# A change to a kernel

A Trainium2 kernel in Tile for eight cores. Each change is traced through the code before it is run; then its result is given, and at the end why.

## The inputs

From the reference program:

~~~python
kernel_name = 'mk_conv_seq_d2_conv_nchw512_54bc01'
~~~

The reference program's inputs, by name, type and shape, before any split over the cores:

~~~text
x: bfloat16 [8, 512, 32, 32]
L0_conv_norm_w: bfloat16 [512]
L0_conv_norm_b: bfloat16 [512]
L0_conv_qkv_w: bfloat16 [1536, 512]
L0_conv_qkv_b: bfloat16 [1536]
L0_conv_proj_w: bfloat16 [512, 512]
L0_conv_proj_b: bfloat16 [512]
L1_conv_norm_w: bfloat16 [512]
L1_conv_norm_b: bfloat16 [512]
L1_conv_proj_w: bfloat16 [1536, 512]
L1_conv_proj_b: bfloat16 [1536]
L1_conv_out_w: bfloat16 [512, 512]
L1_conv_out_b: bfloat16 [512]
~~~

## The kernel

This version passes the check below.

~~~python
from contextlib import nullcontext
import concourse.bass as bass
from concourse import mybir
from concourse.libnrt import (
    PhysicalAddress,
    get_dma_mask_from_physical,
    logical_to_physical_core_id,
)
from concourse.kernels import custom_comms
from concourse.masks import make_identity
BF = mybir.dt.bfloat16
F32 = mybir.dt.float32
ALU = mybir.AluOpType
ACTF = mybir.ActivationFunctionType
ET = mybir.EngineType
NK = 4
T = 1024
EPS = 1e-5
RZ_LO, RZ_HI = 1e-30, 1e29
SHIFT = -40.0
CHUNKS = [[(0, 512), (512, 512)], [(0, 512), (512, 256), (768, 256)]]
ORDER = [
    [(0, 0), (1, 0), (0, 1), (1, 1), (0, 2), (0, 3), (1, 2), (1, 3)],
    [(0, 0), (1, 0), (0, 1), (0, 2), (0, 3), (1, 1), (1, 2), (1, 3), (2, 0), (2, 1), (2, 2), (2, 3)],
]
GROUPS = [[(1,), (2, 4), (5, 6), (3, 7)], [(1, 2, 4), (5, 6, 3), (7,)], [(1,), (2, 4), (5, 6), (3,), (7,)]]
NSEM = [0, 4, 7, 12]
NAMES = [
    ("L0_conv_norm_w", "L0_conv_norm_b", "L0_conv_qkv_w", "L0_conv_qkv_b", "L0_conv_proj_w", "L0_conv_proj_b"),
    ("L1_conv_norm_w", "L1_conv_norm_b", "L1_conv_proj_w", "L1_conv_proj_b", "L1_conv_out_w", "L1_conv_out_b"),
]
def input_shard_spec():
    cores = ("core_a", "core_b", "hbm")
    spec = {"x": (cores, None, None, None)}
    for names in NAMES:
        spec[names[2]] = (cores[:2], cores[2])
        spec[names[4]] = (cores[:2], cores[2])
    return spec
OPTIONAL = 1000
class Item:
    def __init__(self, key, fn, cost, ev, earliest, deadline, deps=()):
        self.key, self.fn, self.cost, self.ev = key, fn, cost, ev
        self.earliest, self.deadline, self.deps = earliest, deadline, deps
class Pipe:
    LAT = 0.2
    def __init__(self):
        self.pe = self.dve = self.act = 0.0
        self.bufs = (0.0, 0.0)
        self.s = [0.0] * 3
        self.ready = {}
    def unit(self):
        self.pe = max(self.pe, self.s[0]) + 0.53
        self.act = max(self.act, self.pe + self.LAT) + 0.904
        self.s = self.s[1:] + [self.act + self.LAT]
    def step(self, st, it):
        pe, dve, bufs, ready = st
        start = max([pe, bufs[0]] + [ready.get(d, 0.0) for d in it.deps])
        end = start + it.cost
        dve = max(dve, end + self.LAT) + it.ev
        return end, dve, (bufs[1], dve + 0.1), {**ready, it.key: dve + 0.1}
    def order(self, items):
        keys = {it.key for it in items}
        best = None
        def go(st, left, done):
            nonlocal best
            if best is not None and st[0] >= best[0][0] - 1e-9 and left:
                return
            if not left:
                if best is None or (st[0], st[1]) < (best[0][0], best[0][1]):
                    best = (st, done)
                return
            names = {it.key for it in left}
            cands = [it for it in left if not any(d in names for d in it.deps)]
            cands.sort(key=lambda it: self.step(st, it)[0] - it.cost)
            for it in cands[:4]:
                go(self.step(st, it), [x for x in left if x is not it], done + [it])
        go((self.pe, self.dve, self.bufs, self.ready), list(items), [])
        self.pe, self.dve, self.bufs, self.ready = best[0]
        return best[1]
class LayerWeights:
    pass
def kernel(tc, ins, outs):
    nc = tc.nc
    out = outs[0]
    with (
        tc.sbuf_pool(name="const", bufs=1) as const,
        tc.sbuf_pool(name="work", bufs=1) as work,
        tc.sbuf_pool(name="pp", bufs=20) as pp,
        tc.psum_pool(name="ps_s", bufs=3) as ps_s,
        tc.psum_pool(name="ps_m", bufs=2) as ps_m,
    ):
        ident = const.tile([128, 128], BF, name="ident")
        grp = const.tile([128, 128], F32, name="grp")
        grp2 = const.tile([128, 128], F32, name="grp2")
        recv = [const.tile([128, 7, NK, ln], BF, name=f"recv{c}") for c, (_, ln) in enumerate(CHUNKS[1])]
        xin = const.tile([128, NK, T], BF, name="xin", tag="xy")
        x1 = const.tile([128, NK, T], BF, name="x1")
        rz = const.tile([128, 2, 64], F32, name="rz")
        good = const.tile([128, 16], F32, name="good")
        goods = const.tile([128, 8, 16], F32, name="goods")
        ones = const.tile([128, 1], F32, name="ones")
        junk2 = const.tile([128, 512], BF, name="junk2")
        smraw = const.tile([48, 128], BF, name="smraw")
        smf = const.tile([128, 48], F32, name="smf")
        smb = const.tile([128, 48], BF, name="smb")
        qT = const.tile([128, 4, T], BF, name="qT")
        kT = const.tile([128, 4, T], BF, name="kT")
        vv = const.tile([128, 8, 8, 65], BF, name="v")
        xn = const.tile([128, NK, T], BF, name="xn")
        aT = const.tile([128, 4, T], BF, name="aT")
        xv = ins["x"][0].rearrange("(k p) h w -> p k (h w)", p=128)
        def load_small(L, eng):
            nw, nb, _, qb, _, pb = (ins[n] for n in NAMES[L])
            r = 24 * L
            eng.dma_start(out=smraw[r:r + 4, :], in_=nw.rearrange("(k q) -> k q", q=128))
            eng.dma_start(out=smraw[r + 4:r + 8, :], in_=nb.rearrange("(k q) -> k q", q=128))
            eng.dma_start(out=smraw[r + 8:r + 12, :], in_=pb.rearrange("(k q) -> k q", q=128))
            bv = qb.rearrange("(p h j d) -> j p h d", p=4, h=2, j=3, d=64)
            for j in range(3):
                eng.dma_start(out=smraw[r + 12 + 4 * j:r + 16 + 4 * j, :].rearrange("p (h d) -> p h d", h=2),
                              in_=bv[j])
        def load_weights(L, eng):
            w = LayerWeights()
            qw, pw = ins[NAMES[L][2]], ins[NAMES[L][4]]
            w.raw = const.tile([128, 4, 256], BF, name=f"wraw{L}")
            w.mine = [const.tile([128, 2, 2, 128], BF, name=f"wmine{L}{i}") for i in range(2)]
            w.all = [const.tile([128, 8, 512], BF, name=f"wall{L}{i}") for i in range(2)]
            w.pb = const.tile([128, 4], F32, name=f"pbe{L}")
            w.s0 = 24 * L
            qv = qw.rearrange("(h j d) c -> h d j c", h=2, j=3)
            for h in range(2):
                eng.dma_start(out=w.raw[h * 64:(h + 1) * 64, 0:3, :], in_=qv[h])
            eng.dma_start(out=w.raw[:, 3, :], in_=pw[:, :])
            return w
        def w_ap(L, k, j, p):
            n = (k % 2) * 256 + (j % 2) * 128
            return W[L].all[j // 2][:, 2 * p + k // 2, n:n + 128]
        for k in range(NK):
            nc.sync.dma_start(out=xin[:, k, :], in_=xv[:, k, :])
        W = [load_weights(0, nc.sync), load_weights(1, nc.sync)]
        load_small(1, nc.sync)
        nc.scalar.preload_act_table_set("natural_log_exp_and_others")
        make_identity(nc, ident[:])
        nc.gpsimd.memset(grp[:], 1.0 / 16.0)
        g3 = grp[:].rearrange("p (g e) -> p g e", e=16)
        nc.gpsimd.affine_select(out=g3, in_=g3, compare_op=ALU.is_ge, fill=0.0, base=0,
                                pattern=[[-16, 8], [0, 16]], channel_multiplier=1)
        nc.gpsimd.affine_select(out=g3, in_=g3, compare_op=ALU.is_ge, fill=0.0, base=15,
                                pattern=[[16, 8], [0, 16]], channel_multiplier=-1)
        nc.gpsimd.memset(good[:], 0.0)
        nc.gpsimd.memset(ones[:], 1.0)
        nc.gpsimd.memset(vv[:, :, :, 64:65], 1.0)
        load_small(0, nc.gpsimd)
        nc.gpsimd.tensor_scalar(out=grp2[:], in0=grp[:], scalar1=1.0 / T, scalar2=None, op0=ALU.mult)
        state = {"wide": True, "n": 0}
        def stage(shape, dt):
            if state["wide"] == "m":
                return ps_m.tile(shape, dt, name="stg", tag="m")
            if state["wide"] == "act":
                return ps_s.tile(shape, dt, name="stg", tag="s", padded_shape=None)
            if state["wide"]:
                state["n"] += 1
                if state["n"] % 5 < 3:
                    return ps_s.tile(shape, dt, name="stg", tag="s", padded_shape=None)
            return ps_m.tile(shape, dt, name="stg", tag="m")
        def wt_item(L, i, eng):
            w = W[L]
            pt = stage([128, 2, 2, 128], BF)
            for kk in range(2):
                for j in range(2):
                    nc.tensor.transpose(pt[:, kk, j, :], w.raw[:, 2 * i + j, kk * 128:(kk + 1) * 128], ident[:])
            if eng == "act":
                nc.scalar.copy(w.mine[i][:], pt[:])
            else:
                nc.vector.tensor_copy(w.mine[i][:], pt[:])
            cc = state["cc"]
            sem = cc.sems[15 if L else 13 + i]
            inc = cc.remote_dma_broadcast_einops(w.all[i][:], w.mine[i][:].rearrange("p a b n -> p (a b n)"),
                                                 remote_sem=sem, repeat="R p f -> S p R f")
            if L == 0:
                cc.wait_inc(sem, inc, acquire=[w.all[i][:]])
            elif i == 1:
                cc.wait_inc(sem, 2 * inc, acquire=[t[:] for t in w.all])
        def small_item(L):
            r = 24 * L
            pt = stage([128, 48], BF)
            if L == 0:
                nc.tensor.transpose(pt[:, 0:24], smraw[0:24, :], ident[0:24, 0:24])
            else:
                nc.tensor.transpose(pt[:], smraw[:], ident[0:48, 0:48])
            nc.scalar.copy(smf[:, r:r + 24], pt[:, r:r + 24])
            nc.scalar.copy(smb[:, r:r + 24], pt[:, r:r + 24])
        def pb_item(L):
            w = W[L]
            pt = stage([128, 4], F32)
            for o in range(4):
                for k in range(4):
                    c = w.s0 + 20 + k
                    nc.tensor.matmul(pt[:, o:o + 1], w_ap(L, k, 3, o), smb[:, c:c + 1],
                                     start=(k == 0), stop=(k == 3))
            nc.vector.tensor_add(w.pb[:], pt[:], smf[:, w.s0 + 8:w.s0 + 12])
        scbi = {}
        def gn_coef(L, pt, k0, k1):
            w = W[L]
            if (L, k0) not in scbi:
                if L not in scbi:
                    scbi[L] = (work.tile([128, NK], F32, name=f"sc{L}"), work.tile([128, NK], F32, name=f"bi{L}"))
                scbi[L, k0] = [work.tile([128, k1 - k0], F32, name=f"gn{n}{L}{k0}") for n in ("m", "v", "n", "r")]
            sc, bi = scbi[L]
            msq, var, nm, rstd = scbi[L, k0]
            nc.scalar.activation(out=msq[:], in_=pt[:, 0, :], func=ACTF.Square)
            nc.vector.tensor_scalar(out=nm[:], in0=pt[:, 0, :], scalar1=-1.0, scalar2=None, op0=ALU.mult)
            nc.vector.scalar_tensor_tensor(out=var[:], in0=pt[:, 1, :], scalar=EPS, in1=msq[:], op0=ALU.add,
                                           op1=ALU.subtract)
            nc.vector.tensor_scalar(out=var[:], in0=var[:], scalar1=EPS, scalar2=None, op0=ALU.max)
            nc.scalar.activation(out=rstd[:], in_=var[:], func=ACTF.Ln)
            nc.scalar.activation(out=rstd[:], in_=rstd[:], func=ACTF.Exp, scale=-0.5)
            nc.vector.tensor_mul(sc[:, k0:k1], rstd[:], smf[:, w.s0 + k0:w.s0 + k1])
            for k in range(k0, k1):
                nc.vector.scalar_tensor_tensor(out=bi[:, k:k + 1], in0=sc[:, k:k + 1], scalar=nm[:, k - k0:k - k0 + 1],
                                               in1=smf[:, w.s0 + 4 + k:w.s0 + 5 + k], op0=ALU.mult, op1=ALU.add)
        def gn_write(L, src, c, k, eng):
            sc, bi = scbi[L]
            sl = slice(c * 512, (c + 1) * 512)
            eng.tensor_scalar(out=xn[:, k, sl], in0=src(k, sl), scalar1=sc[:, k:k + 1], scalar2=bi[:, k:k + 1],
                              op0=ALU.mult, op1=ALU.add)
        def gn_write_all(L, src):
            for c in range(2):
                for k in range(NK):
                    gn_write(L, src, c, k, nc.gpsimd if k == 3 else nc.vector)
        def k_mm(L, j, p, t0, ln, pt, ks):
            w = W[L]
            for k in ks:
                nc.tensor.matmul(pt, w_ap(L, k, j, p), xn[:, k, t0:t0 + ln],
                                 start=(k == 0), stop=(k == NK - 1))
        def k_evac(L, j, p, t0, ln, pt, eng):
            dst = (qT if j == 0 else kT)[:, p, t0:t0 + ln]
            col = W[L].s0 + 12 + 4 * j + p
            if eng == "act":
                nc.scalar.activation(out=dst, in_=pt, func=ACTF.Identity, bias=smf[:, col:col + 1])
            else:
                nc.vector.tensor_scalar(out=dst, in0=pt, scalar1=smf[:, col:col + 1], scalar2=None, op0=ALU.add)
        def k_item(L, j, p, t0, ln):
            pt = stage([128, ln], F32)
            k_mm(L, j, p, t0, ln, pt[:], range(NK))
            k_evac(L, j, p, t0, ln, pt[:], "dve")
        def v_mm(L, p, half, pt, ks):
            w = W[L]
            for s in range(4):
                st = half * 4 + s
                for k in ks:
                    nc.tensor.matmul(pt[:, s, :], xn[:, k, st * 128:(st + 1) * 128],
                                     w_ap(L, k, 2, p), start=(k == 0 and s == 0),
                                     stop=(k == NK - 1 and s == 3))
        def v_evac(p, half, pt):
            nc.vector.tensor_copy(
                vv[:, half * 4:(half + 1) * 4, 2 * p:2 * p + 2, 0:64],
                pt.rearrange("q s (h d) -> q s h d", d=64))
        def v_item(L, p, half):
            pt = stage([128, 4, 128], F32)
            v_mm(L, p, half, pt[:], range(NK))
            v_evac(p, half, pt[:])
        def run_layer(L, emit_out, emit_last, extra, head, after_av=None):
            w = W[L]
            chunks = CHUNKS[L]
            ahead = ()
            if head:
                state["wide"] = True
                ahead = head()
            P = {}
            A = {}
            units = []
            for (c, p) in ORDER[L]:
                ni = 512 // chunks[c][1]
                for i0 in range(0, 8, ni):
                    units.append((c, p, i0, ni))
            batches = [units[b:b + 3] for b in range(0, len(units), 3)]
            NB = len(batches)
            first = {}
            mid = {}
            last = {}
            for b, us in enumerate(batches):
                for (c, p, i0, ni) in us:
                    first.setdefault((c, p), b)
                    if i0 + ni > 4:
                        mid.setdefault((c, p), b)
                    last[(c, p)] = b
            def qk_unit(u):
                c, p, i0, ni = u
                t0, ln = chunks[c]
                s = ps_s.tile([128, 2, ni, ln], F32, name="s", tag="s")
                for ii in range(ni):
                    i = i0 + ii
                    for h in range(2):
                        nc.tensor.matmul(s[:, h, ii, :], kT[h * 64:(h + 1) * 64, p, i * 128:(i + 1) * 128],
                                         qT[h * 64:(h + 1) * 64, p, t0:t0 + ln], start=True, stop=True)
                pr = pp.tile([128, 2, ni, ln], BF, name="pr", tag="pr")
                nc.scalar.activation(out=pr[:], in_=s[:], func=ACTF.Exp, scale=0.125, bias=SHIFT)
                for ii in range(ni):
                    P[(c, p, i0 + ii)] = pr[:, :, ii, :]
            def av_finish(c, p, h, pt):
                t0, ln = chunks[c]
                nj = ln // 128
                if (c, p) not in A:
                    A[(c, p)] = pp.tile([128, nj, 128], BF, name="a", tag="a", bufs=3)
                a = A[(c, p)]
                col = (2 * p + h) * 8 + t0 // 128
                r = rz[:, L, col:col + nj]
                nc.vector.reciprocal(r, pt[:, :, 64])
                nc.vector.tensor_tensor(out=a[:, :, h * 64:(h + 1) * 64], in0=pt[:, :, 0:64],
                                        in1=r.unsqueeze(2).broadcast_to([128, nj, 64]), op=ALU.mult)
            def av_item(c, p, h):
                nj = chunks[c][1] // 128
                pt = ps_m.tile([128, nj, 65], F32, name="avp", tag="m")
                for j in range(nj):
                    for i in range(8):
                        nc.tensor.matmul(pt[:, j, :], P[(c, p, i)][:, h, j * 128:(j + 1) * 128],
                                         vv[:, i, 2 * p + h, :], start=(i == 0), stop=(i == 7))
                av_finish(c, p, h, pt)
            def av_part(c, p, pts, part, ends):
                nj = chunks[c][1] // 128
                for h in range(2):
                    for i in part:
                        for j in range(nj):
                            nc.tensor.matmul(pts[h][:, j, :], P[(c, p, i)][:, h, j * 128:(j + 1) * 128],
                                             vv[:, i, 2 * p + h, :], start=(i == 0 and j == 0),
                                             stop=(i == 7 and j == nj - 1))
                for h in range(2 if ends else 0):
                    av_finish(c, p, h, pts[h])
            def t_item(c, p):
                t0, ln = chunks[c]
                nj = ln // 128
                a = A[(c, p)]
                pt = stage([128, nj, 128], BF)
                for j in range(nj):
                    nc.tensor.transpose(pt[:, j, :], a[:, j, :], ident[:])
                nc.vector.tensor_copy(aT[:, p, t0:t0 + ln], pt[:].rearrange("q j t -> q (j t)"))
            def proj_item(c, o):
                t0, ln = chunks[c]
                pt = stage([128, ln], F32)
                for k in range(4):
                    nc.tensor.matmul(pt[:], w_ap(L, k, 3, o), aT[:, k, t0:t0 + ln],
                                     start=(k == 0), stop=(k == 3))
                emit_out(c, o, pt)
            items = []
            add = lambda *a: items.append(Item(*a))
            for p in range(4):
                kw = (("w", (1, p)),)
                add(("k", p, 0), lambda p=p: k_item(L, 1, p, 0, 512), 1.06, 0.66, -1, first[(0, p)] - 1, kw)
                add(("k", p, 1), lambda p=p: k_item(L, 1, p, 512, 512), 1.06, 0.66, -1, mid[(0, p)] - 1, kw)
                for c, (t0, ln) in enumerate(chunks):
                    f = ln / 512
                    add(("q", p, c), lambda p=p, t0=t0, ln=ln: k_item(L, 0, p, t0, ln), 1.06 * f, 0.12 + 0.54 * f, -1,
                        first[(c, p)] - 1, (("w", (0, p)),))
                for hf in range(2):
                    add(("v", p, hf), lambda p=p, hf=hf: v_item(L, p, hf), 1.09, 0.6, -1, last[(0, p)],
                        (("w", (2, p)),))
            done_t = {}
            lastg = ORDER[L][-1]
            for (c, p) in ORDER[L]:
                if (c, p) == lastg:
                    continue
                f = chunks[c][1] / 512
                e = last[(c, p)] + 1
                for h in range(2):
                    add(("av", c, p, h), lambda c=c, p=p, h=h: av_item(c, p, h), 1.15 * f, 0.2 + 0.25 * f, e, e + h,
                        (("v", p, 0), ("v", p, 1)))
                add(("t", c, p), lambda c=c, p=p: t_item(c, p), 0.27 * f, 0.1 + 0.23 * f, e + 1, e + 2,
                    (("av", c, p, 0), ("av", c, p, 1)))
                done_t[c] = max(done_t.get(c, 0), e + 2)
            for c in range(len(chunks) - 1):
                for o in range(4):
                    f = chunks[c][1] / 512
                    add(("o", c, o), lambda c=c, o=o: proj_item(c, o), 1.06 * f, 0.12 + 0.54 * f, done_t[c],
                        done_t[c] + 1, tuple(("t", c, p) for p in range(4)))
            for key, fn, cost, ev, e, d, deps in extra:
                add(key, fn, cost, ev, e, d(first) if callable(d) else d, deps)
            items.sort(key=lambda it: it.deadline)
            state["wide"] = True
            for it in [it for it in items if it.deadline < 0 or it.key in ahead]:
                if it.key not in ahead:
                    it.fn()
                items.remove(it)
            state["wide"] = False
            pipe = Pipe()
            for b, us in enumerate(batches):
                for u in us:
                    qk_unit(u)
                    pipe.unit()
                acc = 0.0
                pace = 0.0
                for it in items:
                    if it.deadline >= NB:
                        break
                    acc += it.cost
                    pace = max(pace, acc / max(1, it.deadline - b + 1))
                floor = 1.1
                pace = max(pace, floor)
                done = 0.0
                sel = []
                for it in list(items):
                    if it.earliest > b:
                        continue
                    if it.deadline > b and done + it.cost * 0.5 > (floor if it.deadline == OPTIONAL else pace):
                        break
                    sel.append(it)
                    items.remove(it)
                    done += it.cost
                order = pipe.order(sel)
                if b == NB - 1:
                    items = order + items
                    break
                for it in order:
                    it.fn()
            c, p = lastg
            t0, ln = chunks[c]
            ni = 512 // ln
            nj = ln // 128
            pa = ps_s.tile([128, 2, 512], F32, name="avl", tag="s")
            pts = [pa[:, h, 0:nj * 65].rearrange("q (j n) -> q j n", n=65) for h in range(2)]
            for it in [it for it in items if it.key[0] == "av"]:
                it.fn()
            av_part(c, p, pts, range(0, 8 - ni), False)
            for it in [it for it in items if it.key[0] != "av"]:
                it.fn()
            fin = []
            def partial(o, ks=range(-1, 3)):
                if -1 in ks:
                    if L == 1 and o == 3:
                        fin.append(ps_m.tile([128, 512], F32, name="fin3", tag="m")[:, 0:ln])
                    else:
                        if o % 2 == 0:
                            both = ps_s.tile([128, 2, 512], F32, name="fin", tag="s")
                            fin.append(both[:, 0, 0:ln])
                            if not (L == 1 and o == 2):
                                fin.append(both[:, 1, 0:ln])
                res = L == 1 and o >= 2
                for k in ks:
                    if k >= 0:
                        nc.tensor.matmul(fin[o], w_ap(L, k, 3, o), aT[:, k, t0:t0 + ln],
                                         start=(k == 0 and not res), stop=False)
                    elif res:
                        nc.tensor.matmul(fin[o], ident[:], x1[:, o, t0:t0 + ln], start=True, stop=False)
            if L == 0:
                partial(0)
            av_part(c, p, pts, range(8 - ni, 8), True)
            if after_av:
                after_av()
            if L == 1:
                partial(0)
            partial(1)
            if L == 1:
                partial(2, (-1,))
            a = A[lastg]
            pt = ps_m.tile([128, nj, 128], BF, name="tl", tag="m")
            for j in range(nj):
                nc.tensor.transpose(pt[:, j, :], a[:, j, :], ident[:])
            nc.vector.tensor_copy(aT[:, p, t0:t0 + ln], pt[:].rearrange("q j t -> q (j t)"))
            def finish(o):
                nc.tensor.matmul(fin[o], w_ap(L, 3, 3, o), aT[:, 3, t0:t0 + ln], start=False, stop=True)
            if L == 0:
                partial(2)
                partial(3)
                for o in range(4):
                    finish(o)
            else:
                partial(2, range(3))
                finish(0)
                finish(1)
                finish(2)
                partial(3)
                finish(3)
            for o in range(4):
                emit_last(c, o, fin[o])
            state["wide"] = True
        def count_good(L):
            t = work.tile([128, 64], F32, name="inwin")
            nc.vector.tensor_scalar(out=t[:], in0=rz[:, L, :], scalar1=RZ_LO, scalar2=None, op0=ALU.is_ge)
            nc.vector.scalar_tensor_tensor(out=t[:], in0=rz[:, L, :], scalar=RZ_HI, in1=t[:], op0=ALU.is_le,
                                           op1=ALU.mult, accum_out=good[:, L:L + 1])
        def slow_path():
            state["wide"] = True
            xr = [pp.tile([128, T], BF, name="pr", tag="pr") for _ in range(NK)]
            for k in range(NK):
                nc.sync.dma_start(out=xr[k][:], in_=xv[:, k, :])
            g2 = [work.tile([128, 2, NK], F32, name=f"g2_{c}") for c in range(2)]
            for L in range(2):
                w = W[L]
                src = (lambda k, sl: xr[k][:, sl]) if L == 0 else (lambda k, sl: x1[:, k, sl])
                if L == 0:
                    gn_write_all(0, src)
                else:
                    for k0 in (0, 2):
                        pt = stage([128, 2, 2], F32)
                        for c in range(2):
                            nc.tensor.matmul(pt[:], grp2[:], g2[c][:, :, k0:k0 + 2], start=(c == 0), stop=(c == 1))
                        gn_coef(1, pt, k0, k0 + 2)
                    gn_write_all(1, src)
                for p in range(4):
                    for c in range(2):
                        k_item(L, 0, p, c * 512, 512)
                        k_item(L, 1, p, c * 512, 512)
                        v_item(L, p, c)
                for p in range(4):
                    with tc.For_i(0, T, 128) as t0:
                        ts = bass.ds(t0, 128)
                        a = pp.tile([128, 1, 128], BF, name="a", tag="a", bufs=3)
                        qs = pp.tile([128, 1, 128], BF, name="a", tag="a", bufs=3)
                        nc.vector.tensor_copy(qs[:, 0, :], qT[:, p, ts])
                        for h in range(2):
                            hs = slice(h * 64, (h + 1) * 64)
                            s = ps_s.tile([128, 1024], F32, name="s", tag="s")
                            for c in range(2):
                                nc.tensor.matmul(s[:, c * 512:(c + 1) * 512], qs[hs, 0, :],
                                                 kT[hs, p, c * 512:(c + 1) * 512], start=True, stop=True)
                            mx = work.tile([128, 1], F32, name="mx", tag="mx", bufs=2)
                            nc.vector.reduce_max(out=mx[:], in_=s[:], axis=mybir.AxisListType.X)
                            nc.vector.tensor_scalar(out=mx[:], in0=mx[:], scalar1=-0.125, scalar2=None, op0=ALU.mult)
                            pr = pp.tile([128, 1024], BF, name="pr", tag="pr")
                            nc.scalar.activation(out=pr[:], in_=s[:], func=ACTF.Exp, scale=0.125, bias=mx[:])
                            tp = ps_m.tile([128, 8, 128], BF, name="stg", tag="m")
                            for j in range(8):
                                nc.tensor.transpose(tp[:, j, :], pr[:, j * 128:(j + 1) * 128], ident[:])
                            prt = pp.tile([128, 8, 128], BF, name="pr", tag="pr")
                            nc.vector.tensor_copy(prt[:], tp[:])
                            av = ps_m.tile([128, 1, 65], F32, name="avp", tag="m")
                            for j in range(8):
                                nc.tensor.matmul(av[:, 0, :], prt[:, j, :], vv[:, j, 2 * p + h, :], start=(j == 0),
                                                 stop=(j == 7))
                            r = work.tile([128, 1], F32, name="rzs", tag="rzs", bufs=2)
                            nc.vector.reciprocal(r[:], av[:, :, 64])
                            nc.vector.tensor_scalar(out=a[:, 0, hs], in0=av[:, 0, 0:64], scalar1=r[:], scalar2=None,
                                                    op0=ALU.mult)
                        tp = ps_m.tile([128, 1, 128], BF, name="stg", tag="m")
                        nc.tensor.transpose(tp[:, 0, :], a[:, 0, :], ident[:])
                        nc.vector.tensor_copy(aT[:, p, ts], tp[:, 0, :])
                for c in range(2):
                    sl = slice(c * 512, (c + 1) * 512)
                    for o in range(4):
                        pt = stage([128, 512], F32)
                        for k in range(4):
                            nc.tensor.matmul(pt[:], w_ap(L, k, 3, o), aT[:, k, sl], start=(k == 0),
                                             stop=(k == 3))
                        if L == 0:
                            nc.vector.scalar_tensor_tensor(out=x1[:, o, sl], in0=pt[:], scalar=w.pb[:, o:o + 1],
                                                           in1=xr[o][:, sl], op0=ALU.add, op1=ALU.add,
                                                           accum_out=g2[c][:, 0, o:o + 1])
                            nc.scalar.activation(out=junk2[:], in_=x1[:, o, sl], func=ACTF.Square,
                                                 accum_out=g2[c][:, 1, o:o + 1])
                        else:
                            nc.vector.scalar_tensor_tensor(out=x1[:, o, sl], in0=pt[:], scalar=w.pb[:, o:o + 1],
                                                           in1=x1[:, o, sl], op0=ALU.add, op1=ALU.add)
            ymine = nc.dram_tensor("slow_mine", [512, T], BF)
            yall = nc.dram_tensor("slow_all", [8 * 512, T], BF)
            nc.sync.dma_start(out=ymine[:, :].rearrange("(o q) t -> q o t", q=128), in_=x1[:])
            custom_comms.collective(tc, "AllGather", ALU.bypass, [list(range(8))], [ymine[:, :]], [yall[:, :]])
            nc.sync.dma_start(out=out[:, :, :, :].rearrange("b c h w -> (b c) (h w)"), in_=yall[:, :])
        with tc.manual_schedule(engines={ET.PE}):
            with tc.collective(replica_groups=[list(range(8))], sems=16,
                               shared_outs=[t[:] for t in recv + [goods] + W[0].all + W[1].all]) as cc:
                state["cc"] = cc
                def warm(n):
                    pt = ps_m.tile([128, 512], F32, name="warm", tag="m")
                    for _ in range(n):
                        nc.tensor.matmul(pt[:], ident[:], xin[:, 0, 0:512], start=True, stop=True)
                idle = xn[:, 3, 512:1024]
                nc.vector.memset(idle, 0.0)
                pt = ps_m.tile([128, 512], F32, name="warm", tag="m")
                for _ in range(13):
                    nc.tensor.matmul(pt[:], xn[:, 3, 512:640], idle, start=True, stop=True)
                wt_item(0, 0, "act")
                wt_item(0, 1, "dve")
                small_item(0)
                warm(1)
                s0 = work.tile([128, 2, NK], F32, name="s0")
                st = work.tile([128, NK, 2, 6], F32, name="st")
                sa = work.tile([128, NK, 2], F32, name="sa")
                mv = work.tile([128, NK, 2], F32, name="mv")
                half = {(1, 1), (2, 1)}
                for k in range(NK):
                    for c in range(2):
                        xs = xin[:, k, c * 512:(c + 1) * 512]
                        if (k, c) in half:
                            nc.scalar.activation(out=junk2[:], in_=xs, func=ACTF.Identity, scale=1.0 / T,
                                                 accum_out=sa[:, k, 0:1])
                            nc.scalar.activation(out=junk2[:], in_=xs, func=ACTF.Square, scale=1.0 / 32.0,
                                                 accum_out=sa[:, k, 1:2])
                        else:
                            nc.vector.bn_stats(out=st[:, k, c, :], in_=xs)
                    if (k, 1) in half:
                        nc.vector.bn_aggr(out=mv[:, k, :], in_=st[:, k, 0:1, :])
                    else:
                        nc.vector.bn_aggr(out=mv[:, k, :], in_=st[:, k, :, :])
                nc.vector.tensor_mul(s0[:, 1, :], mv[:, :, 0], mv[:, :, 0])
                nc.vector.tensor_add(s0[:, 1, :], s0[:, 1, :], mv[:, :, 1])
                nc.vector.tensor_copy(s0[:, 0, :], mv[:, :, 0])
                for k, _ in sorted(half):
                    nc.vector.scalar_tensor_tensor(out=s0[:, :, k], in0=s0[:, :, k], scalar=0.5, in1=sa[:, k, :],
                                                   op0=ALU.mult, op1=ALU.add)
                pt = stage([128, 2, NK], F32)
                nc.tensor.matmul(pt[:], grp[:], s0[:], start=True, stop=True)
                gn_coef(0, pt, 0, NK)
                warm(7)
                gn_write_all(0, lambda k, sl: xin[:, k, sl])
                def head0():
                    m = [ps_m.tile([128, 512], F32, name="hd", tag="m") for _ in range(2)]
                    k_mm(0, 0, 0, 0, 512, m[0][:], range(NK))
                    k_evac(0, 0, 0, 0, 512, m[0][:], "act")
                    k_mm(0, 1, 0, 0, 512, m[1][:], range(NK))
                    for t0 in (0, 256):
                        k_evac(0, 1, 0, t0, 256, m[1][:, t0:t0 + 256], "dve")
                    return [("k", 0, 0), ("q", 0, 0)]
                x1s = lambda k, sl: x1[:, k, sl]
                g1 = [work.tile([128, 2, NK], F32, name=f"g1_{c}") for c in range(2)]
                def out0(c, o, pt, ap=False):
                    t0, ln = CHUNKS[0][c]
                    nc.vector.scalar_tensor_tensor(out=x1[:, o, t0:t0 + ln], in0=pt if ap else pt[:], scalar=W[0].pb[:, o:o + 1],
                                                   in1=xin[:, o, t0:t0 + ln], op0=ALU.add, op1=ALU.add,
                                                   accum_out=g1[c][:, 0, o:o + 1])
                    nc.scalar.activation(out=junk2[:, 0:ln], in_=x1[:, o, t0:t0 + ln], func=ACTF.Square,
                                         accum_out=g1[c][:, 1, o:o + 1])
                extra0 = [(("pb", 0), lambda: pb_item(0), 0.4, 0.1, 9, 10, ())]
                extra0 += [(("sm", 1), lambda: small_item(1), 0.1, 0.1, 4, 6, ())]
                extra0 += [(("w1", i), lambda i=i: wt_item(1, i, "dve"), 0.27, 0.33, 6, 8 + i, ()) for i in range(2)]
                NC0 = len(CHUNKS[0])
                run_layer(0, out0, lambda c, o, pt: out0(c, o, pt, True), extra0, head0)
                heads = [("k", 0, 0), ("q", 0, 0), ("v", 0, 0)]
                def head1():
                    warm(6)
                    for g in range(2):
                        pt = ps_m.tile([128, 2, 2], F32, name="gst", tag="m")
                        for c in range(NC0):
                            nc.tensor.matmul(pt[:], grp2[:], g1[c][:, :, 2 * g:2 * g + 2], start=(c == 0),
                                             stop=(c == NC0 - 1))
                        gn_coef(1, pt, 2 * g, 2 * g + 2)
                        gn_write(1, x1s, 0, 2 * g, nc.vector if g else nc.gpsimd)
                        gn_write(1, x1s, 0, 2 * g + 1, nc.vector)
                        warm((4, 6)[g])
                    for k, eng in enumerate((nc.gpsimd, nc.gpsimd, nc.vector, nc.gpsimd)):
                        gn_write(1, x1s, 1, k, eng)
                    m = [ps_m.tile([128, 512], F32, name="hd", tag="m") for _ in range(2)]
                    sa = ps_s.tile([128, 2, 512], F32, name="hs", tag="s")
                    vview = sa[:, 0, :].rearrange("q (s n) -> q s n", s=4)
                    for ks in ((0, 1), (2, 3)):
                        k_mm(1, 0, 0, 0, 512, m[0][:], ks)
                        if ks[0]:
                            k_evac(1, 0, 0, 0, 512, m[0][:], "act")
                        k_mm(1, 1, 0, 0, 512, m[1][:], ks)
                        if ks[0]:
                            for t0 in (0, 256):
                                k_evac(1, 1, 0, t0, 256, m[1][:, t0:t0 + 256], "dve")
                        v_mm(1, 0, 0, vview, ks)
                    v_evac(0, 0, vview)
                    count_good(0)
                    return heads
                extra1 = [(("pb", 1), lambda: pb_item(1), 0.4, 0.1, 8, 10, ())]
                y = const.tile([128, NK * T], BF, name="y", tag="xy")
                ych = [y[:, NK * t0:NK * (t0 + ln)].rearrange("q (o t) -> q o t", o=NK) for t0, ln in CHUNKS[1]]
                def send(cc, c, sems):
                    t0, ln = CHUNKS[1][c]
                    for arm in tc.SwitchCoreId([ET.Pool, ET.SP], n=128):
                        rank = arm.logical % 8
                        base = arm.logical - rank
                        phys = [logical_to_physical_core_id(base + r, arm.node_id_4, trn_type="TRN2")
                                for r in range(8)]
                        if rank == 0:
                            if c == 0:
                                cc.wait_entry_barrier(synchronizes=[r[:] for r in recv])
                            ov = [out[r].rearrange("(o q) h w -> q o (h w)", q=128)[:, :, t0:t0 + ln] for r in range(8)]
                            nc.sync.dma_start(out=ov[0], in_=ych[c])
                            for g, ranks in enumerate(GROUPS[c]):
                                n = sum(bin(get_dma_mask_from_physical(phys[r], phys[0])).count("1") for r in ranks)
                                cc.wait_inc(sems[g], n, acquire=[recv[c][:, r - 1] for r in ranks])
                                for r in ranks:
                                    nc.sync.dma_start(out=ov[r], in_=recv[c][:, r - 1])
                        else:
                            pa = PhysicalAddress.from_phys(phys[0], node_id=arm.node_id_4)
                            cc.remote_dma(recv[c][:, rank - 1], ych[c], remote_sem=sems[[rank in g for g in GROUPS[c]].index(True)], pid=pa.pnc,
                                          routing_id=pa.rid,
                                          dma_engine_mask=get_dma_mask_from_physical(phys[rank], phys[0]))
                cnt = [0, 0, 0]
                with nullcontext():
                    def out1(c, o, pt):
                        t0, ln = CHUNKS[1][c]
                        nc.vector.scalar_tensor_tensor(out=ych[c][:, o, :], in0=pt[:], scalar=W[1].pb[:, o:o + 1],
                                                       in1=x1[:, o, t0:t0 + ln], op0=ALU.add, op1=ALU.add)
                        cnt[c] += 1
                        if cnt[c] == 4:
                            send(cc, c, cc.sems[NSEM[c]:NSEM[c + 1]])
                    def last1(c, o, pt):
                        col = W[1].pb[:, o:o + 1]
                        t0, ln = CHUNKS[1][c]
                        if o >= 2:
                            nc.scalar.activation(out=ych[c][:, o, :], in_=pt, func=ACTF.Identity, bias=col)
                        else:
                            nc.vector.scalar_tensor_tensor(out=ych[c][:, o, :], in0=pt, scalar=col,
                                                           in1=x1[:, o, t0:t0 + ln], op0=ALU.add, op1=ALU.add)
                        if o == 3:
                            send(cc, c, cc.sems[NSEM[c]:NSEM[c + 1]])
                    def flag_out():
                        count_good(1)
                        inc = cc.remote_dma_broadcast_einops(goods[:], good[:], remote_sem=cc.sems[12],
                                                             repeat="R p f -> S p R f")
                        cc.wait_inc(cc.sems[12], inc, acquire=[goods[:]])
                    run_layer(1, out1, last1, extra1, head1, flag_out)
            total = work.tile([128, 1], F32, name="total")
            nc.vector.reduce_sum(out=total[:], in_=goods[:, :, 0:2], axis=mybir.AxisListType.XY)
            pt = stage([128, 1], F32)
            nc.tensor.matmul(pt[0:1, :], total[:], ones[:], start=True, stop=True)
            bad = work.tile([1, 1], mybir.dt.int32, name="bad")
            nc.vector.tensor_scalar(out=bad[:], in0=pt[0:1, :], scalar1=float(8 * 128 * 128), scalar2=None,
                                    op0=ALU.not_equal)
        flag = nc.values_load(bad[0:1, 0:1], min_val=0, max_val=1)
        with tc.If(flag != 0, preferred_fallthrough_block=False):
            slow_path()
~~~

## The check

Each version is built for the chip and then run in the instruction-level simulator with its race detector on. The run must end, and the outputs must be finite and agree with the reference within bounds. A version can fail by a data race, a semaphore race, a deadlock, NaN or inf, wrong values, a read of memory that it has not written, or a refusal by the build. The simulator fills memory that was never written with NaN and refuses most reads of bytes that still belong to an earlier tile. Tile gives a tile its slot at its first write; tiles of one tag take their slots in the order in which the code first writes them, while other ready work may be reordered; a deadlock over slots is found when the kernel is built. The race detector takes semaphore waits and drains, with what follows from them, as order. Queue order serves between TensorE's matmuls and transposes, except in the row-tile case below; on another engine it does not order a compute instruction's write after an earlier compute instruction's read, whatever the distance. It also counts as data races, when nothing orders them, two engines on one PSUM bank and 32-partition quadrant, reads included; two matmuls from different row tiles of one tiling mode into one bank and quadrant; and two Pool instructions in which different Q7 cores both read or both write the same 16 partitions, the cores being counted from each operand's start partition. A wait on an engine's compute instruction covers its earlier compute instructions. Most reads of SBUF or PSUM bytes last written under another tensor's name are refused, padding included.

## Change 1, to the kernel above

~~~diff
--- before.py
+++ after.py
@@ -18,7 +18,7 @@
 EPS = 1e-5
 RZ_LO, RZ_HI = 1e-30, 1e29
 SHIFT = -40.0
-CHUNKS = [[(0, 512), (512, 512)], [(0, 512), (512, 256), (768, 256)]]
+CHUNKS = [[(0, 512), (512, 512)], [(0, 512), (512, 384), (896, 128)]]
 ORDER = [
     [(0, 0), (1, 0), (0, 1), (1, 1), (0, 2), (0, 3), (1, 2), (1, 3)],
     [(0, 0), (1, 0), (0, 1), (0, 2), (0, 3), (1, 1), (1, 2), (1, 3), (2, 0), (2, 1), (2, 2), (2, 3)],
@@ -288,16 +288,17 @@
             def qk_unit(u):
                 c, p, i0, ni = u
                 t0, ln = chunks[c]
-                s = ps_s.tile([128, 2, ni, ln], F32, name="s", tag="s")
+                n = ni * ln
+                s = ps_s.tile([128, 2, 512], F32, name="s", tag="s")
                 for ii in range(ni):
                     i = i0 + ii
                     for h in range(2):
-                        nc.tensor.matmul(s[:, h, ii, :], kT[h * 64:(h + 1) * 64, p, i * 128:(i + 1) * 128],
+                        nc.tensor.matmul(s[:, h, ii * ln:(ii + 1) * ln], kT[h * 64:(h + 1) * 64, p, i * 128:(i + 1) * 128],
                                          qT[h * 64:(h + 1) * 64, p, t0:t0 + ln], start=True, stop=True)
-                pr = pp.tile([128, 2, ni, ln], BF, name="pr", tag="pr")
-                nc.scalar.activation(out=pr[:], in_=s[:], func=ACTF.Exp, scale=0.125, bias=SHIFT)
+                pr = pp.tile([128, 2, 512], BF, name="pr", tag="pr")
+                nc.scalar.activation(out=pr[:, :, 0:n], in_=s[:, :, 0:n], func=ACTF.Exp, scale=0.125, bias=SHIFT)
                 for ii in range(ni):
-                    P[(c, p, i0 + ii)] = pr[:, :, ii, :]
+                    P[(c, p, i0 + ii)] = pr[:, :, ii * ln:(ii + 1) * ln]
             def av_finish(c, p, h, pt):
                 t0, ln = chunks[c]
                 nj = ln // 128
~~~

### Trace

**Step 1. The diff, hunk by hunk.**
- Hunk 1, `CHUNKS`: layer 1 becomes `(0, 512), (512, 384), (896, 128)`. It changes `ni`, `nj`, the `units`/`batches` plan, `recv` shapes, `ych` views, `aT`/`qT` slices, and the times at which "pr", "a", "m" and "s" tiles are written and freed.
- Hunk 2, `qk_unit`: `s` becomes a flat [128, 2, 512] F32 tile (tag "s") and `pr` a flat [128, 2, 512] BF tile (tag "pr"). Columns `ii*ln:(ii+1)*ln` are used, and the activation covers `0:n`.

**Step 2. Do the flat tiles read bytes that nobody wrote?**
For ln=512, ni=1 and n=512. For ln=384, ni=512//384=1 and n=384. For ln=128, ni=4 and n=512.
Each h of `s` is 2 KiB, one bank, so every matmul output stays inside a bank (384 fp32 = 1536 bytes; 4 × 128 fp32 = 2048).
The activation reads `s[:, :, 0:n]`, exactly the columns that the matmuls wrote. `P` slices stop at `ni*ln`, so columns 384:512 of `pr` are never read. Closed by `pr[:, :, 0:n]`.

**Step 3. Do the other shapes follow?**
- `recv` holds 7·4·384 and 7·4·128 elements against 2 × 7·4·256 before, the same total.
- `ych` slices `y` at 0, 2048 and 3584, and ends at 4096.
- `rz`: t0//128 gives 0, 4 and 7 with nj 4, 3 and 1, so all eight columns per head are written and `count_good` reads no hole.
- `avp` is [128, 3, 65] or [128, 1, 65], inside one bank.
- - `NSEM` and `GROUPS` go by groups of ranks, not columns.

Shapes and counts are consistent.

**Step 4. The plan of layer 1, by hand.**
`for i0 in range(0, 8, ni)` gives 8 units for each c=0 and c=1 group and 2 for each c=2 group: 32+32+8=72 units, so NB=24 (batches 0 to 23).
Along `ORDER[1]`: (0,0) 0–7, (1,0) 8–15, (0,1) 16–23, (0,2) 24–31, (0,3) 32–39, (1,1) 40–47, (1,2) 48–55, (1,3) 56–63, (2,0) 64–65, (2,1) 66–67, (2,2) 68–69, (2,3) 70–71.
`last` is unit//3:
- (1,2): 55//3 = 18
- (1,3): 63//3 = 21
- (2,0): 65//3 = 21
- (2,1): 67//3 = 22
- (2,2): 69//3 = 23

**Step 5. Are 20 "pr" slots enough now that c=1 groups take 8 tiles?**
The second `av` of a group has deadline e+1 = last+2. An item whose deadline is at most b is always selected, so, except in the last batch, it runs by the end of that batch. From a group's first unit to that point at most about 17 units are written. For (1,3), units 56 to 71 are 16 tiles when the loop ends. That is within `bufs=20`.

**Step 6. When do the "a" tiles free?**
`A[(c, p)] = pp.tile([128, nj, 128], BF, name="a", tag="a", bufs=3)` gives three slots. A slot frees after the group's `t_item`, whose earliest batch is `e + 1`, with e = last+1:
- (1,2): e=19, t earliest 20, deadline 21. It has run by batch 21.
- (1,3): e=22, t earliest 23.
- (2,0): e=22, t earliest 23.
- (2,1): e=23, t earliest 24.
- (2,2): e=24, t earliest 25.

The last batch is 23, and at `if b == NB - 1:` the selected items are not executed: `items = order + items`, then `break`. So the transposes of (1,3), (2,0), (2,1) and (2,2) all fall into the tail, whatever `pace` chose.

**Step 7. The tail, in order.**
First `for it in [it for it in items if it.key[0] == "av"]: it.fn()`, then `av_part(... False)`, then the non-av items, where the transposes sit.
Every `av` of (1,3), (2,0), (2,1) and (2,2) is therefore written before any of their `t` items. `av` of (2,2) has earliest 24, so it cannot be selected at b=23. It comes after `order` and is the last av group.
First writes of "a" tiles in code order: (1,3), (2,0), (2,1), (2,2). That is four live tiles against three slots, with no transpose between them.

**Step 8. Can the fourth tile obtain a slot some other way?**
The DVE write of a(2,2) in `av_finish` needs a slot, which the transposes of a(1,3) or another of the three must release. Those transposes are PE instructions under `tc.manual_schedule(engines={ET.PE})`, so they stay after the av matmuls of (2,2) in PE order.
Could PE simply run ahead to them? Here `state["wide"]` is False, so `t_item` takes its `stage` tile from `ps_m`, tag "m", with 2 slots. av(2,2,0) and av(2,2,1) each took one. av(2,2,0)'s slot frees only after its `av_finish` multiply has read `pt[:, :, 0:64]`, and that multiply is the very instruction that waits for an "a" slot. The multiply of av(2,2,1) writes the same tile and waits too.
The first tail transpose therefore needs an "m" slot, held by a tile whose reader needs an "a" slot, which that transpose must free. No transpose ran earlier, so the cycle is closed. The intervening `av_part` uses `pa` from `ps_s` and frees neither tag.

**Step 9. Does the arithmetic agree with the kernel before the change?**
With 256-wide chunks there were 64 units and NB=22. (1,3) ended at unit 47 and (2,0) at 51, so last was 15 and 17 and both transposes ran inside the loop. Only (2,1), (2,2) and the final (2,3) could be alive in the tail, which is three tiles. The new plan compresses the c=2 groups to two units each, and this creates the fourth.

**Step 10. Remaining places.**
The `proj` items of c=1 have earliest 24, deadline 25, and follow t(1,3), deadline 24, so their data order is right. `send` for c=1 then moves into the tail; its semaphores are unchanged. Layer 0 keeps its chunks and plan.

**Step 11. Weighing.**
Addressing, banks, semaphores and sizes hold. The slot cycle between tag "a" and tag "m" in layer 1's tail does not depend on timing, because code order and the PE order fix it. A cycle over slots is found when the kernel is built, before any value is computed. The forecast is a deadlock.

Verdict before the run: it deadlocks (chance of passing: 4 in 100).

### Result

The version deadlocked.

~~~text
concourse.bass_interp.DeadlockException: Deadlock detected!
Tile a_3245 (needed by I-3247, InstTensorTensor from kernel.py::311) is waiting for a slot of tag 'a' (without tag= or offset=, a tile's tag is its name) of pool 'pp' (bufs=3); all of that tag's slots are held by a_3126, a_3138, a_3222.
Tile stg_3267 (needed by I-3268, InstMatmult from kernel.py::337) is waiting for a slot of tag 'm' of pool 'ps_m' (bufs=2); all of that tag's slots are held by avp_3236, avp_3248.
If the tiles on a line above must be live at the same time, raise bufs= for their tag or give some of them another tag.
Core 0, ins I-3269, InstMatmult from kernel.py::337 deadlocked waiting for instruction I-3268, InstMatmult from kernel.py::337 to start in instruction I-3269
Core 0, ins I-3270, InstMatmult from kernel.py::337 deadlocked waiting for instruction I-3269, InstMatmult from kernel.py::337 to start in instruction I-3270
Core 0, ins I-3271, InstTensorCopy from kernel.py::338 deadlocked waiting for instruction I-3268, InstMatmult from kernel.py::337 to complete in instruction I-3271
Core 0, ins I-3271, InstTensorCopy from kernel.py::338 deadlocked waiting for instruction I-3269, InstMatmult from kernel.py::337 to complete in instruction I-3271
Core 0, ins I-3274, InstTensorCopy from kernel.py::338 deadlocked waiting for instruction I-3268, InstMa
~~~

## Trying a fix

Steps 6 to 8 found this fault. The message shows it: a_3245 lacks a slot while a_3126, a_3138 and a_3222 hold all three, and stg_3267 waits behind avp_3236 and avp_3248. The repair must supply a fourth "a" slot, declared alike in slow_path.

~~~diff
--- before.py
+++ after.py
@@ -304,5 +304,5 @@
                 nj = ln // 128
                 if (c, p) not in A:
-                    A[(c, p)] = pp.tile([128, nj, 128], BF, name="a", tag="a", bufs=3)
+                    A[(c, p)] = pp.tile([128, nj, 128], BF, name="a", tag="a", bufs=4)
                 a = A[(c, p)]
                 col = (2 * p + h) * 8 + t0 // 128
@@ -506,6 +506,6 @@
                     with tc.For_i(0, T, 128) as t0:
                         ts = bass.ds(t0, 128)
-                        a = pp.tile([128, 1, 128], BF, name="a", tag="a", bufs=3)
-                        qs = pp.tile([128, 1, 128], BF, name="a", tag="a", bufs=3)
+                        a = pp.tile([128, 1, 128], BF, name="a", tag="a", bufs=4)
+                        qs = pp.tile([128, 1, 128], BF, name="a", tag="a", bufs=4)
                         nc.vector.tensor_copy(qs[:, 0, :], qT[:, p, ts])
                         for h in range(2):
~~~

Four slots hold (1,3), (2,0), (2,1) and (2,2), so both multiplies of (2,2) run and release the "m" tiles. The transposes then free "a" slots before (2,3) needs one. The extra slot costs 1 KiB per partition; the printed tiles sum to roughly 206,000 bytes of about 212,800, so it should fit. The c=1 projections and their send now run in the tail, where a hidden fault could still show, but their order looks sound. Chance of passing: 87 in 100.

The patched version passed the check.

The run confirms that four "a" slots end the deadlock and that no second fault showed, in the c=1 send of the tail either; the patched version was not run on a chip. The patch cures the fault and keeps the new chunks, for 1 KiB more per partition. No run tested whether the two `slow_path` lines had to change. A fourth slot is not the only repair: by the printed code, though no run tested it, the tail could be mended instead by running the transpose of (1,3) before `av` of (2,2).

## Why change 1 failed

The deciding rule is Tile's: a tile takes its slot at its first write, and tiles of one tag are first written in code order. With 256-wide chunks, (1,3) and (2,0) were transposed inside the loop, so at most (2,1) and (2,2) waited together in the tail, within `bufs=3`. The build of the failing version stops during ordering, so no program exists and no chip is reached.

The trace in hindsight. Steps 6 to 8 decided it. Recounted: 72 units and 24 batches, with `last` of 18, 21, 21, 22 and 23 and transposes of the last four from 23, 23, 24 and 25; before the change, 64 units and 22 batches. For step 5 the largest "pr" span comes to 16 units, inside its stated bound. The first result said nothing about steps 2, 3 and 10, since the build stopped first; the pass of the patched version agrees with them.

To carry over. When a change of chunk widths alters how many units a group takes, recount which tiles of each tag are still unread when the schedule reaches its av-first tail. Compare that count with `bufs`, and check whether the reader that frees a slot itself needs a tile of another full tag, or stands in its engine's fixed order behind an instruction that waits for such a slot.
